# A change to a kernel

A Trainium2 kernel in raw Bass. Each change is traced through the code before it is run; then its result is given, and at the end why.

## The inputs

From the reference program:

~~~python
kernel_name = 'mk_prb_d1_jaxref_r8_b86ce2'
_drawn_inputs = setup_inputs
def setup_inputs(seed: int=0):
    np.random.seed(seed)
    _w = jnp.asarray
    def _L0_attn_setup():
        import jax, jax.numpy as jnp
        import numpy as np
        LN_EPS = 1e-05
        DENOM_EPS = 1e-06
        NUM_HEADS = 16
        def _layer_norm(x, gamma, beta):
            mu = jnp.mean(x, axis=-1, keepdims=True)
            var = jnp.mean(jnp.square(x - mu), axis=-1, keepdims=True)
            return (x - mu) * jax.lax.rsqrt(var + LN_EPS) * gamma + beta
        key = jax.random.key(seed)
        k1, k2, k3 = jax.random.split(key, 3)
        B, L, D = (4, 512, 128)
        x = jax.random.normal(k1, (B, L, D), dtype=jnp.float32)
        gamma = jnp.ones((D,), dtype=jnp.float32)
        beta = jnp.zeros((D,), dtype=jnp.float32)
        Wqkv = jax.random.normal(k2, (D, 3 * D), dtype=jnp.float32) / np.sqrt(D)
        Wout = jax.random.normal(k3, (D, D), dtype=jnp.float32) / np.sqrt(D)
        return {'x': x, 'gamma': gamma, 'beta': beta, 'Wqkv': Wqkv, 'Wout': Wout}
    _L0_attn_in = _L0_attn_setup()
    def _L0_ffn_setup():
        import jax, jax.numpy as jnp
        import numpy as np
        B, C, D = (2, 256, 128)
        I = 256
        E, K = (8, 2)
        CF = 1.25
        key = jax.random.key(seed)
        k1, k2, k3, k4 = jax.random.split(key, 4)
        scale = 0.02
        return {'hidden_states': jax.random.normal(k1, (B, C, D), jnp.float32), 'Wg': jax.random.normal(k2, (E, D), jnp.float32) * scale, 'W1': jax.random.normal(k3, (E, D, 2 * I), jnp.float32) * scale, 'W2': jax.random.normal(k4, (E, I, D), jnp.float32) * scale}
    _L0_ffn_in = _L0_ffn_setup()
    _d = {'L0_attn_x': _L0_attn_in['x'], 'L0_attn_gamma': _L0_attn_in['gamma'], 'L0_attn_beta': _L0_attn_in['beta'], 'L0_attn_Wqkv': _L0_attn_in['Wqkv'], 'L0_attn_Wout': _L0_attn_in['Wout'], 'L0_ffn_Wg': _L0_ffn_in['Wg'], 'L0_ffn_W1': _L0_ffn_in['W1'], 'L0_ffn_W2': _L0_ffn_in['W2']}
    _x0 = _d['L0_attn_x']
    _d['L0_attn_x'] = jax.random.normal(jax.random.fold_in(jax.random.key(seed), 1), (2, 1024, 128), dtype=_x0.dtype)
    del _x0
    return _d
def setup_inputs(seed=0):
    import zlib
    import numpy as np
    out = dict(_drawn_inputs(seed))
    spreads = {'L0_attn_gamma': (1.0, 0.6), 'L0_attn_beta': (0.0, 0.492)}
    factors = {'L0_ffn_Wg': 8.0, 'L0_ffn_W1': 8.0, 'L0_ffn_W2': 8.0}
    for name, (base, spread) in spreads.items():
        noise = np.random.default_rng([zlib.crc32(name.encode()), seed]).standard_normal(out[name].shape)
        drawn = base * np.exp(spread * noise) if base else spread * noise
        out[name] = jnp.asarray(drawn.astype(out[name].dtype))
    for name, factor in factors.items():
        out[name] = (out[name] * factor).astype(out[name].dtype)
    return out
~~~

## The kernel

This version passes the check below. Parts that the changes do not touch are left out, as marked.

~~~python
from contextlib import ExitStack
import concourse.bass as bass
from concourse import mybir
F32 = mybir.dt.float32
F32R = mybir.dt.float32r
F16 = mybir.dt.float16
BF16 = mybir.dt.bfloat16
I32 = mybir.dt.int32
ALU = mybir.AluOpType
ACT = mybir.ActivationFunctionType
AX = mybir.AxisListType
P = 128
LN_EPS = 1e-5
DENOM_EPS = 1e-6
HEADS = 16
TOP_K = 2
CAPACITY_FACTOR = 1.25
GROUP = 4
DENSE = 1
EARLY = 2
KV_LAG = 6
QUERIES_AT = {5: 0, 7: 1}
RESULTS_AT = 2
CHUNKS = ((0, 4), (4, 16))
BUSY = (0, 0, 0, 0)
W1_IN_QKV = {4: 1}
LOW_X_IN_QKV = {0: 2, 2: 3}
LOW_IN_QKV = {6: 1}
W1_IN_STEP = {(0, 1): 2, (2, 1): 3, (4, 0): 4, (6, 0): 5, (8, 0): 6, (10, 0): 7}
LOW_IN_STEP = {(1, 1): 2, (3, 1): 3, (5, 1): 4, (7, 1): 5, (9, 1): 6, (11, 1): 7}
SUMS_IN_STEP = {(1, 1): (("dense", 0),), (2, 1): (("first", 0), ("kept", 1)), (4, 1): (("first", 1), ("kept", 3)), (6, 1): (("first", 2), ("kept", 5)),
                (8, 1): (("first", 3), ("kept", 7)), (10, 1): (("early", 0),), (12, 1): (("early", 1),),
                (14, 1): (("choice", 0),), (15, 1): (("choice", 1), ("dense", 15))}
DROPPED = 16384.0
FIRST_PARTS = ((0, 2), (2, 3))
PARTS = ((0, 3), (3, 2))
LAST = 2
TOKEN, RANKS, GATES, ROW = 128, 129, 131, 136
def moe_attention_block(nc, x, gamma, beta, wqkv, wout, wg_t, w1, w2, out):
    B, L, D = x.shape
    N = B * L
    E, _, F2 = w1.shape
    F = F2 // 2
    T = N // P
    G = T // GROUP
    TB = L // P
    CAP = int(N * TOP_K * CAPACITY_FACTOR / E)
    ST = CAP // P
    R = E - DENSE
    RT = R * ST
    HD = D // HEADS
    FC = F // P
    QKV = 3 * D
    KVW = D + HEADS
    assert D == P and CAP % P == 0 and sum(n for _, n in PARTS) == ST == sum(n for _, n in FIRST_PARTS)
    assert N <= 2048 and FC == 2
    assert CHUNKS[-1][1] == T and all(t % GROUP == 0 for chunk in CHUNKS for t in chunk)
    assert TOKEN == D and DENSE == 1
    routed_steps = [(e, j0, nj) for e in range(DENSE, E) for j0, nj in (FIRST_PARTS if e == DENSE else PARTS)]
    all_token_steps = [(e, g * GROUP, GROUP, None) for e in range(DENSE) for g in range(G)]
    steps = [all_token_steps[EARLY]] + [(e, j0, nj, r) for r, (e, j0, nj) in enumerate(routed_steps)] \
        + all_token_steps[EARLY + 1:]
    S = len(steps)
    step_of_routed = [s for s in range(S) if steps[s][3] is not None]
    assert step_of_routed == list(range(1, S - 1))
    U = T // 2
    pieces = []
    for u in range(U + 2):
        pieces += ([("numerators", u)] if u < U else []) \
            + ([("transposes", u - 1)] if 0 <= u - 1 < U else []) \
            + ([("projection", u - 2)] if u >= 2 else [])
    pe_pieces = [("numerators", 0), ("numerators", 1)]
    for u in range(U + 2):
        pe_pieces += ([("numerators", u + 2)] if u + 2 < U else []) \
            + ([("transposes", u - 1)] if 0 <= u - 1 < U else []) \
            + ([("projection", u - 2)] if u >= 2 else [])
    sum_tiles, sums_with = [], {}
    def note_sum(name, tiles):
        sum_tiles.append(tiles)
        sums_with[name] = len(sum_tiles)
    for kind, u in pieces:
        if kind == "projection" and u % 2 == 0:
            note_sum((kind, u), (2 * u, 2 * u + 1))
    for s in range(S):
        for c in range(FC):
            for kind, i in SUMS_IN_STEP.get((s, c), ()):
# ... lines 87 to 90 left out
                elif kind == "choice":
                    for g in range(G):
                        note_sum((kind, i, g), tuple(range(g * GROUP, (g + 1) * GROUP)))
                else:
                    for j in range(GROUP):
                        note_sum((kind, i), ((all_token_steps if kind == "early" else steps)[i][1] + j,))
    for i in range(LAST):
        for g in range(G):
            note_sum(("last", i, g), tuple(range(g * GROUP, (g + 1) * GROUP)))
    def earlier_sum(index, tiles):
        return max([i + 1 for i in range(index) if set(sum_tiles[i]) & set(tiles)], default=0)
    def by_partition(ap):
        return ap.rearrange("b l d -> (b l) d").rearrange("(g p j) d -> p g j d", p=P, j=GROUP)
    x_tiles = by_partition(x)
    out_tiles = by_partition(out)
    x_slots = nc.dram_tensor("x_slots", [R * CAP + TOP_K * N, ROW], F32).ap()
    x_slots_tiles = x_slots[0:R * CAP, :].rearrange("(r p j) w -> p r j w", p=P, j=ST)
    spare = nc.dram_tensor("spare", [P, ROW], F32).ap()
    y_rows = nc.dram_tensor("y_rows", [TOP_K * N + 2 * CAP, D], F32).ap()
    y_last = [nc.dram_tensor(f"y_last{i}", [TOP_K * N + 2 * CAP, D], F32).ap() for i in range(LAST)]
    y_rows_tiles = y_rows[0:TOP_K * N, :].rearrange("(k p t) d -> p k t d", p=P, t=T)
    y_last_tiles = [y[0:N, :].rearrange("(p t) d -> p t d", p=P) for y in y_last]
    with ExitStack() as ctx:
        def sb(name, shape, dt=F32):
            return ctx.enter_context(nc.sbuf_tensor(name, shape, dt))
        def sem(name):
            return ctx.enter_context(nc.semaphore(name))
        xs = sb("xs", [P, T, D])
        acc = xs
        xa = sb("xa", [P, T, ROW])
        xn = xa[:, :, 0:D]
        xT_hi = sb("xT_hi", [P, N], F32R)
        xT_lo = sb("xT_lo", [P, N], F32R)
        w1_raw = sb("w1_raw", [P, E, F2])
        w1_hi = sb("w1_hi", [P, E, F2], F32R)
        w1_lo = sb("w1_lo", [P, E, F2], F32R)
# ... lines 127 to 143 left out
        rank = sb("rank", [P, T, E])
        vacant = sb("vacant", [P, 2, ST, ROW])
        zeros = sb("zeros", [P, D])
        spare_i = sb("spare_i", [P, 1], I32)
# ... lines 148 to 173 left out
        no_slot = sb("no_slot", [P, TOP_K, T])
        gate_dense = sb("gate_dense", [P, T])
        gate_part = sb("gate_part", [P, T])
        gate_pair = sb("gate_pair", [P, RT, TOP_K])
        gate_slot = sb("gate_slot", [P, RT])
        choice_row = sb("choice_row", [P, RT])
        target_i = sb("target_i", [P, RT], I32)
        rows = sb("rows", [P, RT, ROW])
        xg_hi = [sb(f"xg_hi{i}", [P, 3 * P], F32R) for i in range(2)]
        xg_lo = [sb(f"xg_lo{i}", [P, 3 * P], F32R) for i in range(2)]
        y_early = sb("y_early", [P, EARLY, GROUP * P])
        gelu = [sb(f"gelu{i}", [P, GROUP * P]) for i in range(2)]
        hid = [sb(f"hid{i}", [P, FC, GROUP * P]) for i in range(2)]
        pre = sb("pre", [P, T, 2 * D])
        wqkv_g, beta_cols = (pre[:, 0:2, :].rearrange("p t n -> p (t n)")[:, a:b] for a, b in ((0, QKV), (QKV, QKV + P)))
        xT = pre[:, T // 2:T, :].rearrange("p t n -> p (t n)")
        val = sb("val", [P, T, D + 2])
        expo = sb("expo", [P, T, 2 * D])
        qT = sb("qT", [P, N])
        state = [sb(f"state{b}", [P, KVW]) for b in range(B)]
        den = [sb(f"den{i}", [P, 2, HEADS]) for i in range(4)]
        den_inv = [sb(f"den_inv{i}", [P, 2, HEADS]) for i in range(2)]
        att = [sb(f"att{i}", [P, 2, D]) for i in range(2)]
        v_bias = [att[b][:, 0, :] for b in range(B)]
        attT = [sb(f"attT{i}", [P, 2 * P]) for i in range(2)]
        fetched = expo[:, :, :].rearrange("p (k h) c -> p k (h c)", k=2).rearrange("p k (t d) -> p k t d", d=D)
        fetched_last = (pre[:, 0:T // 2, :].rearrange("p t (h d) -> p (t h) d", d=D),
                        qT[:, :].rearrange("p (t d) -> p t d", d=D))
        bank_x = [ctx.enter_context(nc.psum_tensor(f"bank_x{i}", [P, 512], F32)) for i in range(2)]
        bank_h = [ctx.enter_context(nc.psum_tensor(f"bank_h{i}", [P, 512], F32)) for i in range(4)]
        bank_y = ctx.enter_context(nc.psum_tensor("bank_y", [P, 512], F32))
        bank_a = ctx.enter_context(nc.psum_tensor("bank_a", [P, 512], F32))
        logit_bank = [bank[:, 384:384 + (t1 - t0) * E].rearrange("p (t e) -> p t e", e=E)
                      for bank, (t0, t1) in zip((bank_y, bank_a), CHUNKS)]
        before_bank = [bank[:, 0:(t1 - t0) * E].rearrange("p (t e) -> p t e", e=E)
                       for bank, (t0, t1) in zip((bank_h[3], bank_y), CHUNKS)]
        numerator_bank = (bank_h[0], bank_h[1], bank_y, bank_a)
        kv_bank = (bank_y, bank_a)
        projection_bank = (bank_h[2], bank_h[3])
        down_bank = (bank_y, bank_a)
        x_in = [sem(f"x_in{g}") for g in range(G)]
        small_in = sem("small_in")
        w1_in = [sem(f"w1_in{i}") for i in range(E // 2)]
        w2_in = [sem(f"w2_in{i}") for i in range(2)]
        vacant_stored = sem("vacant_stored")
        zeros_stored = sem("zeros_stored")
        rows_out = sem("rows_out")
        rows_in = [sem(f"rows_in{e}") for e in range(R)]
        y_stored = [sem(f"y_stored{i}") for i in range(2)]
        y_last_stored = [sem(f"y_last_stored{i}") for i in range(LAST)]
        fetched_in = [[sem(f"fetched_in{k}_{g}") for g in range(G)] for k in range(TOP_K)]
        last_in = [[sem(f"last_in{i}_{g}") for g in range(G)] for i in range(LAST)]
        out_stored = sem("out_stored")
        busy_ready = sem("busy_ready")
        ident_ready = sem("ident_ready")
        vacant_ready = sem("vacant_ready")
        spare_stored = sem("spare_stored")
        zeros_ready = sem("zeros_ready")
        const_ready = sem("const_ready")
        pool_step = sem("pool_step")
        dve_step = sem("dve_step")
        eps_ready = sem("eps_ready")
        mv_ready = sem("mv_ready")
        std1_ready = sem("std1_ready")
        nmi_ready = sem("nmi_ready")
        xn_ready = sem("xn_ready")
        xn_act_ready = sem("xn_act_ready")
        xT_raw = sem("xT_raw")
        xT_hi_ready = sem("xT_hi_ready")
        xT_late_ready = sem("xT_late_ready")
        xT_ready = sem("xT_ready")
        beta_ready = sem("beta_ready")
        wqkv_hi_ready = sem("wqkv_hi_ready")
        wqkv_ready = sem("wqkv_ready")
        logits_ready = sem("logits_ready")
        w1_hi_ready = sem("w1_hi_ready")
        w1_lo_ready = sem("w1_lo_ready")
        gap_ready = sem("gap_ready")
        gap_exp_ready = sem("gap_exp_ready")
        assigned_ready = sem("assigned_ready")
        before_ready = sem("before_ready")
        slots_ready = sem("slots_ready")
        kept_ready = sem("kept_ready")
        gates_ready = sem("gates_ready")
        bias_raw = sem("bias_raw")
        bias_ready = sem("bias_ready")
        std_both_ready = sem("std_both_ready")
        qkv_raw = sem("qkv_raw")
        pre_ready = sem("pre_ready")
        val_ready = sem("val_ready")
        exp_ready = sem("exp_ready")
        qk_ready = sem("qk_ready")
        kv_added = sem("kv_added")
        qT_raw = sem("qT_raw")
        qT_ready = sem("qT_ready")
        state_ready = sem("state_ready")
        att_raw = sem("att_raw")
        den_ready = sem("den_ready")
        att_ready = sem("att_ready")
        attT_raw = sem("attT_raw")
        attT_ready = sem("attT_ready")
        proj_raw = sem("proj_raw")
        proj_kept = sem("proj_kept")
        early_up = sem("early_up")
        early_gelu = sem("early_gelu")
        early_hid = sem("early_hid")
        early_down = sem("early_down")
        early_y = sem("early_y")
        xg_raw = sem("xg_raw")
        xg_hi_ready = sem("xg_hi_ready")
        xg_lo_ready = sem("xg_lo_ready")
        gate_ready = sem("gate_ready")
        target_ready = sem("target_ready")
        up_done = sem("up_done")
        gelu_ready = sem("gelu_ready")
        hid_ready = sem("hid_ready")
        down_done = sem("down_done")
        y_evac = sem("y_evac")
        acc_added = sem("acc_added")
        block = ctx.enter_context(nc.Block())
        @block.sync
        def _(sp):
            for g in range(G):
                sp.dma_start(xs[:, g * GROUP:(g + 1) * GROUP, :],
                             x_tiles[:, g, :, :]).then_inc(x_in[g], 16)
            def load_w1(i):
                sp.dma_start(w1_raw[:, 2 * i:2 * i + 2, :],
                             w1[2 * i:2 * i + 2].rearrange("e p n -> p e n")).then_inc(w1_in[i], 16)
            load_w1(0)
            sp.wait_ge(vacant_ready, 2)
            for r in range(R):
                sp.dma_start(x_slots_tiles[:, r, :, :], vacant[:, r % 2, :, :]).then_inc(vacant_stored, 16)
            sp.dma_start(w2_sb[:, 0:2, :, :],
                         w2[0:2].rearrange("e (c p) d -> p e c d", p=P)).then_inc(w2_in[0], 16)
            for i in range(1, E // 2):
                load_w1(i)
            sp.dma_start(w2_sb[:, 2:E, :, :],
                         w2[2:E].rearrange("e (c p) d -> p e c d", p=P)).then_inc(w2_in[1], 16)
            sp.wait_ge(zeros_ready, 1)
            for k in range(TOP_K):
                sp.dma_start(y_rows_tiles[:, k, :, :],
                             zeros[:, :].unsqueeze(1).broadcast_to((P, T, D))).then_inc(zeros_stored, 16)
            for i in range(LAST):
                sp.dma_start(y_last_tiles[i][:, :, :],
                             zeros[:, :].unsqueeze(1).broadcast_to((P, T, D))).then_inc(zeros_stored, 16)
            sp.wait_ge(rows_out, 16 * TOP_K * T)
            for r in range(R):
                sp.dma_start(rows[:, r * ST:(r + 1) * ST, :], x_slots_tiles[:, r, :, :]).then_inc(rows_in[r], 16)
            for i in range(2):
                sp.wait_ge(y_stored[i], 16 * ST * len(range(i, R - LAST, 2)))
            for k in range(TOP_K):
                for g in range(G):
                    sp.dma_start(fetched[:, k, g * GROUP:(g + 1) * GROUP, :],
                                 y_rows_tiles[:, k, g * GROUP:(g + 1) * GROUP, :]).then_inc(fetched_in[k][g], 16)
            for i in range(LAST):
                sp.wait_ge(y_last_stored[i], 16 * ST)
                for g in range(G):
                    sp.dma_start(fetched_last[i + 2 - LAST][:, g * GROUP:(g + 1) * GROUP, :],
                                 y_last_tiles[i][:, g * GROUP:(g + 1) * GROUP, :]).then_inc(last_in[i][g], 16)
            for g in range(G):
                sp.wait_ge(acc_added, sums_with["last", LAST - 1, g])
                sp.dma_start(out_tiles[:, g, :, :],
                             acc[:, g * GROUP:(g + 1) * GROUP, :]).then_inc(out_stored, 16)
            sp.wait_ge(out_stored, 16 * G)
        @block.gpsimd
        def _(pool):
            count = [0]
            def link(ins):
                count[0] += 1
                ins.then_inc(pool_step, 1)
                pool.wait_ge(pool_step, count[0])
            link(nc.gpsimd.memset(ident[:], 0.0))
            nc.gpsimd.affine_select(out=ident[:], in_=ident[:], compare_op=ALU.not_equal, fill=1.0,
                                    base=0, pattern=[[-1, P]], channel_multiplier=1).then_inc(ident_ready, 1)
            link(nc.gpsimd.memset(vacant[:], 0.0))
            for i in range(2):
                nc.gpsimd.iota(vacant[:, i, :, TOKEN:TOKEN + 1], pattern=[[P, ST], [0, 1]], base=TOP_K * N + i * CAP,
                               channel_multiplier=1, allow_small_or_imprecise_dtypes=True).then_inc(vacant_ready, 1)
            link(nc.gpsimd.iota(spare_i[:], pattern=[[0, 1]], base=0, channel_multiplier=1))
            link(nc.gpsimd.memset(xa[:, :, D:ROW], 0.0))
            nc.gpsimd.iota(xa[:, :, TOKEN:TOKEN + 1], pattern=[[1, T], [0, 1]], base=0,
                           channel_multiplier=T, allow_small_or_imprecise_dtypes=True)
            nc.gpsimd.memset(zeros[:], 0.0).then_inc(zeros_ready, 1)
            link(nc.gpsimd.memset(earlier[:], 1.0))
            nc.gpsimd.affine_select(out=earlier[:], in_=earlier[:], compare_op=ALU.is_gt, fill=0.0,
                                    base=0, pattern=[[1, P]], channel_multiplier=-1)
            nc.gpsimd.memset(ones_bf[:], 1.0)
            link(nc.gpsimd.memset(same[:], 0.0))
            nc.gpsimd.affine_select(out=same[:], in_=same[:], compare_op=ALU.not_equal, fill=1.0,
                                    base=0, pattern=[[-1, P]], channel_multiplier=1)
            nc.gpsimd.iota(rank[:], pattern=[[0, T], [-1, E]], base=E, channel_multiplier=0,
                           allow_small_or_imprecise_dtypes=True)
            nc.gpsimd.iota(no_slot[:], pattern=[[N, TOP_K], [P, T]], base=R * CAP, channel_multiplier=1,
                           allow_small_or_imprecise_dtypes=True)
            link(nc.gpsimd.memset(first_slot[:], DROPPED))
            nc.gpsimd.iota(first_slot[:, :, DENSE:E], pattern=[[0, T], [CAP, R]], base=0,
                           channel_multiplier=0, allow_small_or_imprecise_dtypes=True).then_inc(const_ready, 1)
            link(nc.gpsimd.memset(head_cols[:], 1.0))
            link(nc.gpsimd.affine_select(out=head_cols[:], in_=head_cols[:], compare_op=ALU.is_ge, fill=0.0,
                                         base=0, pattern=[[-HD, HEADS]], channel_multiplier=1))
            link(nc.gpsimd.affine_select(out=head_cols[:], in_=head_cols[:], compare_op=ALU.is_ge, fill=0.0,
                                         base=HD - 1, pattern=[[HD, HEADS]], channel_multiplier=-1))
# ... lines 376 to 382 left out
            for h, (t0, t1) in enumerate(CHUNKS):
# ... lines 384 to 386 left out
                for k in range(TOP_K):
                    for t in range(t0, t1):
                        nc.gpsimd.indirect_dma_start(
                            x_slots, bass.IndirectOffsetOnAxis(ap=slot_i[:, k, t:t + 1], axis=0), xa[:, t, :], None,
                        ).then_inc(rows_out, 16)
            pool.wait_ge(zeros_stored, 16 * (TOP_K + LAST))
            for r in range(R):
                last = r - (R - LAST)
                if 2 <= r and last < 0:
                    pool.wait_ge(y_stored[r % 2], 16 * ST * (r // 2))
                pool.wait_ge(target_ready, r + 1)
                for n in range(r * ST, (r + 1) * ST):
                    pool.wait_ge(y_evac, n + 1)
                    nc.gpsimd.indirect_dma_start(
                        y_rows if last < 0 else y_last[last],
                        bass.IndirectOffsetOnAxis(ap=target_i[:, n:n + 1], axis=0), rows[:, n, 0:D], None,
                    ).then_inc(y_stored[r % 2] if last < 0 else y_last_stored[last], 16)
        @block.scalar
        def _(act):
            act.dma_start(wqkv_sb[:, :], wqkv).then_inc(small_in, 16)
            act.dma_start(wg_sb[:, :], wg_t).then_inc(small_in, 16)
            act.dma_start(gamma_sb[:, :], gamma).then_inc(small_in, 16)
            act.dma_start(beta_sb[:, :], beta).then_inc(small_in, 16)
            act.dma_start(wout_sb[:, :], wout).then_inc(small_in, 16)
            def root(g0, g1):
                act.wait_ge(mv_ready, g1)
                nc.scalar.activation(std1[:, g0 * GROUP:g1 * GROUP], mv[:, g0 * GROUP:g1 * GROUP, 1],
                                     ACT.Sqrt, bias=eps[:, 0:1]).then_inc(std1_ready, g1 - g0)
            def normalise(g):
                act.wait_ge(nmi_ready, g + 1)
                for t in range(g * GROUP + (2 if g < 2 else 0), (g + 1) * GROUP):
                    ins = nc.scalar.activation(xn[:, t, :], xs[:, t, :], ACT.Identity, scale=inv1[:, t:t + 1],
                                               bias=nmi[:, t:t + 1])
                ins.then_inc(xn_act_ready, 1)
            def transposed(g):
                act.wait_ge(xT_raw, g + 1)
                nc.scalar.activation(xT[:, g * 512:(g + 1) * 512], bank_x[g % 2][:, :],
                                     ACT.Copy).then_inc(xT_ready, 1)
            def upper_transposed(g):
                act.wait_ge(xT_ready, g + 1)
                nc.scalar.activation(xT_hi[:, g * 512:(g + 1) * 512], xT[:, g * 512:(g + 1) * 512],
                                     ACT.Copy).then_inc(xT_hi_ready, 1)
            def upper_w1(e):
                act.wait_ge(w1_in[e // 2], 16)
                nc.scalar.activation(w1_hi[:, e, :], w1_raw[:, e, :], ACT.Copy).then_inc(w1_hi_ready, 1)
            act.wait_ge(eps_ready, 1)
            nc.scalar.activation(unused[:, 0:1], eps[:, :], ACT.Sqrt)
            def early_gelus(i, c):
                act.wait_ge(early_up, FC * i + c + 1)
                if i >= 1:
                    act.wait_ge(early_hid, FC * (i - 1) + c + 1)
                nc.scalar.activation(gelu[c][:, :], bank_h[2 * c][:, :], ACT.Gelu).then_inc(early_gelu, 1)
            def gap_power(h):
                t0, t1 = CHUNKS[h]
                act.wait_ge(gap_ready, h + 1)
                nc.scalar.activation(gap_exp[:, t0:t1], gap[:, t0:t1], ACT.Exp).then_inc(gap_exp_ready, 1)
            root(0, 1)
            normalise(0)
            root(1, 2)
            transposed(0)
            normalise(1)
            upper_w1(0)
            root(2, G)
            nc.scalar.activation(std_both[:, :], mv[:, :, 1], ACT.Sqrt, bias=eps_squared[:, 0:1],
                                 scale=1.0 + LN_EPS).then_inc(std_both_ready, 1)
            nc.scalar.activation(unused[:, 1:2], eps[:, :], ACT.Exp)
            transposed(1)
            gap_power(0)
            normalise(2)
            normalise(3)
            transposed(2)
            upper_transposed(0)
            transposed(3)
            upper_transposed(1)
            early_gelus(0, 0)
            act.wait_ge(small_in, 16 * 5)
            nc.scalar.activation(wqkv_g, wqkv_sb[:, :], ACT.Copy, scale=gamma_sb[:, 0:1])
            early_gelus(0, 1)
            gap_power(1)
            nc.scalar.activation(wqkv_hi[:, :], wqkv_sb[:, :], ACT.Copy, scale=gamma_sb[:, 0:1]).then_inc(wqkv_hi_ready, 1)
            act.wait_ge(bias_raw, 1)
            nc.scalar.activation(bias[:, 0:2 * D], bank_x[1][:, 0:2 * D], ACT.Copy, bias=1.0)
            nc.scalar.activation(bias[:, 2 * D:QKV], bank_x[1][:, 2 * D:QKV], ACT.Copy).then_inc(bias_ready, 1)
            upper_transposed(2)
            nc.scalar.activation(unused[:, 2:3], eps[:, :], ACT.Gelu)
            early_gelus(1, 0)
# ... lines 473 to 475 left out
            def scaled_values(t):
                nc.scalar.activation(val[:, t, 0:D], bank_h[t % 4][:, 2 * D:QKV], ACT.Copy,
                                     scale=inv2[:, t:t + 1]).then_inc(val_ready, 1)
            def early_evacuate(i):
                act.wait_ge(early_down, i + 1)
                nc.scalar.activation(y_early[:, i, :], bank_x[i][:, :], ACT.Copy).then_inc(early_y, 1)
            def queries_transposed(g):
                act.wait_ge(qT_raw, g + 1)
                nc.scalar.activation(qT[:, g * 512:(g + 1) * 512], bank_x[g % 2][:, :],
                                     ACT.Copy).then_inc(qT_ready, 1)
            def attention_piece(kind, u):
                if kind == "numerators":
                    act.wait_ge(att_raw, u + 1)
                    if u >= 4:
                        act.wait_ge(att_ready, u - 3)
                    both = numerator_bank[u % 4][:, 0:2 * KVW].rearrange("p (t c) -> p t c", t=2)
                    nc.scalar.activation(den[u % 4][:, :, :], both[:, :, D:KVW], ACT.Copy,
                                         bias=DENOM_EPS).then_inc(den_ready, 1)
                elif kind == "transposes":
                    act.wait_ge(attT_raw, u + 1)
                    if u >= 2:
                        act.wait_ge(proj_raw, u - 1)
                    nc.scalar.activation(attT[u % 2][:, :], bank_x[1][:, 0:2 * P],
                                         ACT.Copy).then_inc(attT_ready, 1)
                elif u % 2 == 1:
                    act.wait_ge(proj_raw, u + 1)
                    nc.scalar.activation(val[:, 2 * u:2 * u + 2, 0:D],
                                         projection_bank[1][:, 0:2 * D].rearrange("p (t d) -> p t d", t=2),
                                         ACT.Copy).then_inc(proj_kept, 1)
# ... lines 505 to 517 left out
                    queries_transposed(QUERIES_AT[u])
            queries_transposed(G - 2)
            attention_piece("numerators", 0)
            queries_transposed(G - 1)
            def split_rows(s):
                r = steps[s][3]
                cols = steps[s][2] * P
                act.wait_ge(xg_raw, r + 1)
                if r >= 2:
                    act.wait_ge(up_done, FC * (step_of_routed[r - 2] + 1))
                nc.scalar.activation(xg_hi[r % 2][:, 0:cols], bank_x[0][:, 0:cols],
                                     ACT.Copy).then_inc(xg_hi_ready, 1)
            def evacuate(s):
                e, j0, nj, _ = steps[s]
                act.wait_ge(gate_ready, e - DENSE + 1)
                act.wait_ge(down_done, s + 1)
                for j in range(nj):
                    n = (e - DENSE) * ST + j0 + j
                    nc.scalar.activation(rows[:, n, 0:D], down_bank[s % 2][:, j * D:(j + 1) * D], ACT.Copy,
                                         scale=gate_slot[:, n:n + 1]).then_inc(y_evac, 1)
            for piece in pieces[1:]:
                attention_piece(*piece)
            nc.scalar.activation(unused[:, 2:3], eps[:, :], ACT.Gelu)
            for s in range(S):
                cols = steps[s][2] * P
                if s == S - 1:
                    evacuate(s - 1)
                for c in range(FC):
                    i = FC * s + c
                    act.wait_ge(up_done, i + 1)
                    if i >= 2:
                        act.wait_ge(hid_ready, i - 1)
                    nc.scalar.activation(gelu[i % 2][:, 0:cols], bank_h[2 * c][:, 0:cols],
                                         ACT.Gelu).then_inc(gelu_ready, 1)
                    if (s, c) in W1_IN_STEP:
                        upper_w1(W1_IN_STEP[s, c])
                    if s == 2 and c == 0:
                        evacuate(1)
                    if c == (1 if s == 0 else 0) and s + 1 < S and steps[s + 1][3] is not None:
                        split_rows(s + 1)
                if 3 <= s < S - 1:
                    evacuate(s - 1)
        @block.vector
        def _(dve):
            count = [0]
            def link(ins):
                count[0] += 1
                ins.then_inc(dve_step, 1)
                dve.wait_ge(dve_step, count[0])
            nc.vector.memset(busy[:], 0.0).then_inc(busy_ready, 1)
            nc.vector.memset(eps_squared[:], LN_EPS * LN_EPS)
            nc.vector.memset(eps[:], LN_EPS).then_inc(eps_ready, 1)
            nc.vector.memset(minus_one[:], -1.0)
            nc.vector.memset(val[:, :, D:D + 2], 1.0)
            def sums_of_squares(g):
                dve.wait_ge(x_in[g], 16)
                for t in range(g * GROUP, (g + 1) * GROUP):
                    ins = nc.vector.bn_stats(stats[:, t, :], xs[:, t, :])
                link(ins)
            def moments(g):
                for t in range(g * GROUP, (g + 1) * GROUP):
                    ins = nc.vector.bn_aggr(mv[:, t, :], stats[:, t, :])
                ins.then_inc(mv_ready, 1)
            def inverse(g0, g1):
                t0, t1 = g0 * GROUP, g1 * GROUP
                dve.wait_ge(std1_ready, g1)
                link(nc.vector.reciprocal(inv1[:, t0:t1], std1[:, t0:t1]))
                nc.vector.scalar_tensor_tensor(nmi[:, t0:t1], mv[:, t0:t1, 0], -1.0, inv1[:, t0:t1],
                                               ALU.mult, ALU.mult).then_inc(nmi_ready, g1 - g0)
            def normalise(g):
                for t in range(g * GROUP, g * GROUP + 2):
                    ins = nc.vector.tensor_scalar(xn[:, t, :], xs[:, t, :], mv[:, t, 0:1], inv1[:, t:t + 1],
                                                  ALU.subtract, ALU.mult)
                ins.then_inc(xn_ready, 1)
            sums_of_squares(0)
            moments(0)
            sums_of_squares(1)
            inverse(0, 1)
            normalise(0)
            moments(1)
            sums_of_squares(2)
            inverse(1, 2)
            normalise(1)
            moments(2)
            sums_of_squares(3)
            moments(3)
            def of_chunk(ap, h):
                return ap[:, CHUNKS[h][0]:CHUNKS[h][1]]
            def over_experts(ap, h):
                return ap.unsqueeze(2).broadcast_to((P, CHUNKS[h][1] - CHUNKS[h][0], E))
# ... lines 608 to 628 left out
            def gates(h):
                first, second = of_chunk(xa, h)[:, :, GATES], of_chunk(xa, h)[:, :, GATES + 1]
                dve.wait_ge(gap_exp_ready, h + 1)
                link(nc.vector.tensor_scalar(of_chunk(gate_sum, h), of_chunk(gap_exp, h), 1.0, None, ALU.add))
                link(nc.vector.reciprocal(first, of_chunk(gate_sum, h)))
                nc.vector.tensor_tensor(second, first, of_chunk(gap_exp, h), ALU.mult).then_inc(gates_ready, 1)
# ... lines 635 to 649 left out
            def lower_transposed(g):
                dve.wait_ge(xT_hi_ready, g + 1)
                nc.vector.tensor_tensor(xT_lo[:, g * 512:(g + 1) * 512], xT[:, g * 512:(g + 1) * 512],
                                        xT_hi[:, g * 512:(g + 1) * 512].bitcast(F32),
                                        ALU.subtract).then_inc(xT_late_ready, 1)
            def lower_w1(e):
                dve.wait_ge(w1_hi_ready, e + 1)
                nc.vector.tensor_tensor(w1_lo[:, e, :], w1_raw[:, e, :], w1_hi[:, e, :].bitcast(F32),
                                        ALU.subtract).then_inc(w1_lo_ready, 1)
            def early_hidden(i, c):
                dve.wait_ge(early_gelu, FC * i + c + 1)
                nc.vector.tensor_tensor(hid[i % 2][:, c, :], gelu[c][:, :], bank_h[2 * c + 1][:, :],
                                        ALU.mult).then_inc(early_hid, 1)
# ... lines 663 to 685 left out
            def queries_keys(t):
                dve.wait_ge(qkv_raw, t + 1)
                nc.vector.scalar_tensor_tensor(pre[:, t, :], bank_h[t % 4][:, 0:2 * D], inv2[:, t:t + 1],
                                               bias[:, 0:2 * D], ALU.mult, ALU.add).then_inc(pre_ready, 1)
            def state_of(b):
                dve.wait_ge(const_ready, 2)
                dve.wait_ge(kv_added, b + 1)
                kv = kv_bank[b][:, 0:D + 2]
                link(nc.vector.tensor_scalar(v_bias[b], bias[:, 2 * D:QKV], kv[:, D:D + 1], None, ALU.mult))
                link(nc.vector.tensor_tensor(v_bias[b], v_bias[b], kv[:, 0:D], ALU.add))
                nc.vector.tensor_tensor(state[b][:, 0:D], v_bias[b], head_block[:, :], ALU.mult)
                nc.vector.tensor_scalar(state[b][:, D:KVW], head_cols[:, :], kv[:, D:D + 1], None,
                                        ALU.mult).then_inc(state_ready, 1)
            def elu(u):
                dve.wait_ge(exp_ready, u + 1)
                nc.vector.scalar_tensor_tensor(pre[:, 2 * u:2 * u + 2, :], expo[:, 2 * u:2 * u + 2, :], 1.0,
                                               pre[:, 2 * u:2 * u + 2, :], ALU.min, ALU.max).then_inc(qk_ready, 1)
# ... lines 703 to 715 left out
            def before_sum(tiles):
                if earlier_sum(sums[0], tiles):
                    dve.wait_ge(acc_added, earlier_sum(sums[0], tiles))
                sums[0] += 1
            def add_rows(name, g, arrived, came):
                group = slice(g * GROUP, (g + 1) * GROUP)
                dve.wait_ge(arrived, 16)
                before_sum(tuple(range(g * GROUP, (g + 1) * GROUP)))
                nc.vector.tensor_tensor(acc[:, group, :], acc[:, group, :], came[:, group, :],
                                        ALU.add).then_inc(acc_added, 1)
            def attention_piece(kind, u):
                if kind == "numerators":
                    dve.wait_ge(den_ready, u + 1)
                    both = numerator_bank[u % 4][:, 0:2 * KVW].rearrange("p (t c) -> p t c", t=2)
                    link(nc.vector.reciprocal(den_inv[u % 2][:, :, :], den[u % 4][:, :, :]))
                    if u >= 2:
                        dve.wait_ge(attT_raw, u - 1)
                    nc.vector.tensor_tensor(
                        att[u % 2][:, :, :].rearrange("p t (h c) -> p t h c", h=HEADS),
                        both[:, :, 0:D].rearrange("p t (h c) -> p t h c", h=HEADS),
                        den_inv[u % 2][:, :, :].unsqueeze(3).broadcast_to((P, 2, HEADS, HD)), ALU.mult).then_inc(att_ready, 1)
                elif kind == "projection" and u % 2 == 0:
                    dve.wait_ge(proj_raw, u + 1)
                    before_sum((2 * u, 2 * u + 1))
                    nc.vector.tensor_tensor(acc[:, 2 * u:2 * u + 2, :], acc[:, 2 * u:2 * u + 2, :],
                                            projection_bank[u % 2][:, 0:2 * D].rearrange("p (t d) -> p t d", t=2),
                                            ALU.add).then_inc(acc_added, 1)
            def add_kept(u):
                dve.wait_ge(proj_kept, (u + 1) // 2)
                before_sum((2 * u, 2 * u + 1))
                nc.vector.tensor_tensor(acc[:, 2 * u:2 * u + 2, :], acc[:, 2 * u:2 * u + 2, :],
                                        val[:, 2 * u:2 * u + 2, 0:D], ALU.add).then_inc(acc_added, 1)
            def add_first(g):
                group = slice(g * GROUP, (g + 1) * GROUP)
                dve.wait_ge(xn_act_ready, g + 1)
                before_sum(tuple(range(g * GROUP, (g + 1) * GROUP)))
                nc.vector.tensor_tensor(acc[:, group, :], acc[:, group, :], xn[:, group, :],
                                        ALU.add).then_inc(acc_added, 1)
            def dense_gates():
                link(nc.vector.tensor_tensor(gate_dense[:, :], chosen[:, 0, :, 0], xa[:, :, GATES], ALU.mult))
                link(nc.vector.tensor_tensor(gate_part[:, :], chosen[:, 1, :, 0], xa[:, :, GATES + 1], ALU.mult))
                link(nc.vector.tensor_tensor(gate_dense[:, :], gate_dense[:, :], gate_part[:, :], ALU.add))
                link(nc.vector.tensor_tensor(gate_dense[:, :], gate_dense[:, :], kept[:, :], ALU.mult))
            def add_early(i):
                _, t0, nt, _ = all_token_steps[i]
                dve.wait_ge(early_y, i + 1)
                for j in range(nt):
                    before_sum((t0 + j,))
                    nc.vector.scalar_tensor_tensor(
                        acc[:, t0 + j, :], y_early[:, i, j * D:(j + 1) * D], gate_dense[:, t0 + j:t0 + j + 1],
                        acc[:, t0 + j, :], ALU.mult, ALU.add).then_inc(acc_added, 1)
            def split_rows(s):
                r = steps[s][3]
                cols = steps[s][2] * P
                dve.wait_ge(xg_hi_ready, r + 1)
                nc.vector.tensor_tensor(xg_lo[r % 2][:, 0:cols], bank_x[0][:, 0:cols],
                                        xg_hi[r % 2][:, 0:cols].bitcast(F32),
                                        ALU.subtract).then_inc(xg_lo_ready, 1)
            def slot_targets(e):
                tiles = slice((e - DENSE) * ST, (e - DENSE + 1) * ST)
                if e < E - LAST:
                    link(nc.vector.tensor_scalar(choice_row[:, tiles], rows[:, tiles, RANKS + 1], float(E - e), float(N),
                                                 ALU.is_equal, ALU.mult))
                    ins = nc.vector.tensor_tensor(target_i[:, tiles], choice_row[:, tiles], rows[:, tiles, TOKEN], ALU.add)
                else:
                    ins = nc.vector.tensor_copy(target_i[:, tiles], rows[:, tiles, TOKEN])
                ins.then_inc(target_ready, 1)
            def slot_gates(e):
                first = (e - DENSE) * ST
                dve.wait_ge(rows_in[e - DENSE], 16)
                link(nc.vector.scalar_tensor_tensor(
                    gate_pair[:, first:first + ST, :], rows[:, first:first + ST, RANKS:RANKS + TOP_K], float(E - e),
                    rows[:, first:first + ST, GATES:GATES + TOP_K], ALU.is_equal, ALU.mult))
                nc.vector.tensor_reduce(gate_slot[:, first:first + ST], gate_pair[:, first:first + ST, :],
                                        AX.X, ALU.add).then_inc(gate_ready, 1)
            def add_dense(s):
                _, t0, nt, _ = steps[s]
                dve.wait_ge(down_done, s + 1)
                for j in range(nt):
                    before_sum((t0 + j,))
                    nc.vector.scalar_tensor_tensor(
                        acc[:, t0 + j, :], down_bank[s % 2][:, j * D:(j + 1) * D],
                        gate_dense[:, t0 + j:t0 + j + 1], acc[:, t0 + j, :], ALU.mult, ALU.add).then_inc(acc_added, 1)
            attention_piece(*pieces[0])
            state_of(1)
            for piece in pieces[1:]:
                attention_piece(*piece)
            for s in range(S):
                cols = steps[s][2] * P
                for c in range(FC):
# ... lines 806 to 809 left out
                    nc.vector.tensor_tensor(hid[s % 2][:, c, 0:cols], gelu[i % 2][:, 0:cols],
                                            bank_h[2 * c + 1][:, 0:cols], ALU.mult).then_inc(hid_ready, 1)
                    if c == (1 if s == 0 else 0) and s + 1 < S and steps[s + 1][3] is not None:
                        split_rows(s + 1)
                        if steps[s + 1][1] == 0:
# ... lines 815 to 818 left out
                    for kind, n in SUMS_IN_STEP.get((s, c), ()):
# ... lines 820 to 825 left out
                        elif kind == "dense":
                            if n == 0:
                                dense_gates()
                            add_dense(n)
                        else:
                            for g in range(G):
                                add_rows(("choice", n, g), g, fetched_in[n][g], fetched[:, n, :, :])
            for i in range(LAST):
                for g in range(G):
                    add_rows(("last", i, g), g, last_in[i][g], fetched_last[i + 2 - LAST])
        @block.tensor
        def _(pe):
            def product(dst, halves):
                (a_hi, a_lo), (b_hi, b_lo) = halves
                nc.tensor.matmul(dst, a_lo, b_hi, start=True, stop=False)
                nc.tensor.matmul(dst, a_hi, b_lo, start=False, stop=False)
                return nc.tensor.matmul(dst, a_hi, b_hi, start=False, stop=True)
            def x_halves(t):
                return xT_hi[:, t * P:(t + 1) * P], xT_lo[:, t * P:(t + 1) * P]
# ... lines 845 to 854 left out
            def logits_group(g):
                pe.wait_ge(xT_ready, g + 1)
                h = [t0 <= g * GROUP < t1 for t0, t1 in CHUNKS].index(True)
                t0, t1 = CHUNKS[h]
                for t in range(g * GROUP, (g + 1) * GROUP):
                    ins = nc.tensor.matmul(logit_bank[h][:, t - t0, :], xT[:, t * P:(t + 1) * P], wg_sb[:, :],
                                           start=True, stop=True)
                if (g + 1) * GROUP == t1:
                    ins.then_inc(logits_ready, 1)
# ... lines 864 to 884 left out
            def stay_busy(n):
                for _ in range(n):
                    nc.tensor.matmul(bank_h[2][:, :], busy[:, 0:P], busy[:, :], start=True, stop=True)
# ... lines 888 to 898 left out
            def wait_halves(g):
                pe.wait_ge(xT_late_ready, g + 1)
            def qkv_tile(t):
                wait_halves(t // GROUP)
                if t >= 4:
                    pe.wait_ge(val_ready, t - 3)
                elif t % 2 == 0:
                    pe.wait_ge(early_gelu, FC + t // 2 + 1)
                    pe.wait_ge(early_hid, FC + t // 2 + 1)
                product(bank_h[t % 4][:, 0:QKV], (x_halves(t), (wqkv_hi[:, :], wqkv_lo[:, :]))).then_inc(qkv_raw, 1)
# ... lines 909 to 963 left out
            def queries(g):
                if g >= 2:
                    pe.wait_ge(qT_ready, g - 1)
                else:
                    pe.wait_ge(early_y, EARLY)
                for j in range(GROUP):
# ... lines 970 to 981 left out
            def attention_piece(kind, u):
                if kind == "numerators":
                    if u == 0:
                        pe.wait_ge(state_ready, 1)
                        pe.wait_ge(val_ready, T)
                    elif u == 3:
                        pe.wait_ge(state_ready, 2)
                    pe.wait_ge(qT_ready, u // 2 + 1)
                    if u >= 4:
                        pe.wait_ge(att_ready, u - 3)
                    for i in range(2):
                        t = 2 * u + i
                        ins = nc.tensor.matmul(numerator_bank[u % 4][:, i * KVW:(i + 1) * KVW], qT[:, t * P:(t + 1) * P],
                                               state[t // TB][:, :], start=True, stop=True)
                    ins.then_inc(att_raw, 1)
                elif kind == "transposes":
                    pe.wait_ge(att_ready, u + 1)
                    if u >= 1:
                        pe.wait_ge(attT_ready, u)
                    else:
                        pe.wait_ge(qT_ready, G)
                    for i in range(2):
                        ins = nc.tensor.transpose(bank_x[1][:, i * P:(i + 1) * P], att[u % 2][:, i, :], ident[:, :])
                    ins.then_inc(attT_raw, 1)
                else:
                    pe.wait_ge(attT_ready, u + 1)
                    if u >= 2 and u % 2 == 0:
                        pe.wait_ge(acc_added, sums_with["projection", u - 2])
                    elif u >= 2:
                        pe.wait_ge(proj_kept, (u - 1) // 2)
                    else:
                        pe.wait_ge(val_ready, T)
                    for i in range(2):
                        ins = nc.tensor.matmul(projection_bank[u % 2][:, i * D:(i + 1) * D], attT[u % 2][:, i * P:(i + 1) * P],
                                               wout_sb[:, :], start=True, stop=True)
                    ins.then_inc(proj_raw, 1)
# ... lines 1018 to 1023 left out
            def transpose_slots(s):
                e, j0, nj, r = steps[s]
                if j0 == 0:
                    pe.wait_ge(rows_in[e - DENSE], 16)
                if r >= 1:
                    pe.wait_ge(xg_lo_ready, r)
                else:
                    pe.wait_ge(qT_ready, G)
                for j in range(nj):
                    n = (e - DENSE) * ST + j0 + j
                    ins = nc.tensor.transpose(bank_x[0][:, j * P:(j + 1) * P], rows[:, n, 0:D], ident[:, :])
                ins.then_inc(xg_raw, 1)
            def up(s):
                e, j0, nj, r = steps[s]
                cols = nj * P
                if r is None:
                    right = xT_hi[:, j0 * P:j0 * P + cols], xT_lo[:, j0 * P:j0 * P + cols]
                else:
                    pe.wait_ge(xg_lo_ready, r + 1)
                    right = xg_hi[r % 2][:, 0:cols], xg_lo[r % 2][:, 0:cols]
                if e >= 1:
                    pe.wait_ge(w1_lo_ready, e + 1)
                for c in range(FC):
                    if c == 1 and s >= 1 and s + 1 < S and steps[s + 1][3] is not None:
                        if s == 2:
                            down(1)
                        transpose_slots(s + 1)
                    if s >= 1:
                        pe.wait_ge(gelu_ready, FC * (s - 1) + c + 1)
                        pe.wait_ge(hid_ready, FC * (s - 1) + c + 1)
                    elif c == 0:
                        pe.wait_ge(att_ready, U)
                    elif c == 1:
                        pe.wait_ge(acc_added, sums_with["projection", U - 2])
                        pe.wait_ge(proj_kept, U // 2)
                    for i, first in enumerate((c * P, F + c * P)):
                        left = w1_hi[:, e, first:first + P], w1_lo[:, e, first:first + P]
                        ins = product(bank_h[2 * c + i][:, 0:cols], (left, right))
                        if i == 1:
                            ins.then_inc(up_done, 1)
            def down(s):
                e, _, nj, _ = steps[s]
                pe.wait_ge(hid_ready, FC * (s + 1))
                if s >= 3:
                    pe.wait_ge(y_evac, (steps[s - 2][0] - DENSE) * ST + steps[s - 2][1] + steps[s - 2][2])
                elif s == 2:
                    pe.wait_ge(acc_added, sums_with["dense", 0])
                else:
                    pe.wait_ge(att_ready, U)
                pe.wait_ge(w2_in[min(e // 2, 1)], 16)
                for j in range(nj):
                    for c in range(FC):
                        ins = nc.tensor.matmul(down_bank[s % 2][:, j * D:(j + 1) * D], hid[s % 2][:, c, j * P:(j + 1) * P],
                                               w2_sb[:, e, c, :], start=(c == 0), stop=(c == FC - 1))
                ins.then_inc(down_done, 1)
            for piece in pe_pieces[2:]:
                attention_piece(*piece)
            up(0)
            transpose_slots(1)
            down(0)
            for s in range(1, S):
                if s == S - 1:
                    down(s - 1)
                up(s)
                if 3 <= s < S - 1:
                    down(s - 1)
            down(S - 1)
def kernel(L0_attn_x, L0_attn_gamma, L0_attn_beta, L0_attn_Wqkv, L0_attn_Wout, L0_ffn_Wg, L0_ffn_W1, L0_ffn_W2):
    import numpy as np
    import concourse.bacc as bacc
    from concourse.bass_utils import run_bass_kernel_spmd
    laid_out = {
        "x": L0_attn_x,
        "gamma": np.asarray(L0_attn_gamma).reshape(-1, 1),
        "beta": np.asarray(L0_attn_beta).reshape(-1, 1),
        "wqkv": L0_attn_Wqkv,
        "wout": L0_attn_Wout,
        "wg_t": np.asarray(L0_ffn_Wg).T,
        "w1": L0_ffn_W1,
        "w2": L0_ffn_W2,
    }
    nc = bacc.Bacc("TRN2", target_bir_lowering=False, num_devices=1)
    arrays, args = {}, []
    for name, a in laid_out.items():
        a = np.ascontiguousarray(a)
        arrays[f"in_{name}"] = a
        args.append(nc.dram_tensor(f"in_{name}", a.shape, mybir.dt.from_np(a.dtype), kind="ExternalInput").ap())
    shape = np.asarray(L0_attn_x).shape
    args.append(nc.dram_tensor("out_block", shape, F32, kind="ExternalOutput").ap())
    moe_attention_block(nc, *args)
    r = run_bass_kernel_spmd(nc, [arrays], core_ids=[0])
    return r.results[0]["out_block"]
~~~

## The check

Each version is built for the chip and then run in the instruction-level simulator with its race detector on. The run must end, and the outputs must be finite and agree with the reference within bounds. A version can fail by a data race, a semaphore race, a deadlock, NaN or inf, wrong values, a read of memory that it has not written, or a refusal by the build. The simulator fills memory that was never written with NaN and refuses most reads of bytes that still belong to an earlier tile.

## Change 1, to the kernel above

~~~diff
--- before.py
+++ after.py
@@ -299,12 +299,15 @@
             def load_w1(i):
                 sp.dma_start(w1_raw[:, 2 * i:2 * i + 2, :],
                              w1[2 * i:2 * i + 2].rearrange("e p n -> p e n")).then_inc(w1_in[i], 16)
-            load_w1(0)
+            def load_w1_of(e):
+                sp.dma_start(w1_raw[:, e, :], w1[e]).then_inc(w1_in[e // 2], 16)
+            load_w1_of(0)
             sp.wait_ge(vacant_ready, 2)
             for r in range(R):
                 sp.dma_start(x_slots_tiles[:, r, :, :], vacant[:, r % 2, :, :]).then_inc(vacant_stored, 16)
             sp.dma_start(w2_sb[:, 0:2, :, :],
                          w2[0:2].rearrange("e (c p) d -> p e c d", p=P)).then_inc(w2_in[0], 16)
+            load_w1_of(1)
             for i in range(1, E // 2):
                 load_w1(i)
             sp.dma_start(w2_sb[:, 2:E, :, :],
@@ -327,10 +330,10 @@
                                  y_rows_tiles[:, k, g * GROUP:(g + 1) * GROUP, :]).then_inc(fetched_in[k][g], 16)
             for i in range(LAST):
                 sp.wait_ge(y_last_stored[i], 16 * ST)
-                for g in range(G):
+                for g in range(0, G, 2 if i == LAST - 1 else 1):
                     sp.dma_start(fetched_last[i + 2 - LAST][:, g * GROUP:(g + 1) * GROUP, :],
                                  y_last_tiles[i][:, g * GROUP:(g + 1) * GROUP, :]).then_inc(last_in[i][g], 16)
-            for g in range(G):
+            for g in range(0, G, 2):
                 sp.wait_ge(acc_added, sums_with["last", LAST - 1, g])
                 sp.dma_start(out_tiles[:, g, :, :],
                              acc[:, g * GROUP:(g + 1) * GROUP, :]).then_inc(out_stored, 16)
@@ -427,7 +430,7 @@
                 nc.scalar.activation(xT_hi[:, g * 512:(g + 1) * 512], xT[:, g * 512:(g + 1) * 512],
                                      ACT.Copy).then_inc(xT_hi_ready, 1)
             def upper_w1(e):
-                act.wait_ge(w1_in[e // 2], 16)
+                act.wait_ge(w1_in[e // 2], 32 if e == 1 else 16)
                 nc.scalar.activation(w1_hi[:, e, :], w1_raw[:, e, :], ACT.Copy).then_inc(w1_hi_ready, 1)
             act.wait_ge(eps_ready, 1)
             nc.scalar.activation(unused[:, 0:1], eps[:, :], ACT.Sqrt)
@@ -557,6 +560,13 @@
                         split_rows(s + 1)
                 if 3 <= s < S - 1:
                     evacuate(s - 1)
+            act.wait_ge(y_last_stored[LAST - 1], 16 * ST)
+            for g in range(1, G, 2):
+                act.dma_start(fetched_last[1][:, g * GROUP:(g + 1) * GROUP, :],
+                              y_last_tiles[LAST - 1][:, g * GROUP:(g + 1) * GROUP, :]).then_inc(last_in[LAST - 1][g], 16)
+            for g in range(1, G, 2):
+                act.wait_ge(acc_added, sums_with["last", LAST - 1, g])
+                act.dma_start(out_tiles[:, g, :, :], acc[:, g * GROUP:(g + 1) * GROUP, :]).then_inc(out_stored, 16)
         @block.vector
         def _(dve):
             count = [0]
@@ -1079,8 +1089,8 @@
             for piece in pe_pieces[2:]:
                 attention_piece(*piece)
             up(0)
+            down(0)
             transpose_slots(1)
-            down(0)
             for s in range(1, S):
                 if s == S - 1:
                     down(s - 1)
~~~

### Trace

1. Hunks in order.
   - H1: SP's `load_w1(0)` splits into `load_w1_of(0)`, before the vacant stores, and `load_w1_of(1)`, after the first w2 load. Both write `w1_raw` and increment `w1_in[0]`.
   - H2: SP's last fetch with `i == LAST - 1` takes only g = 0, 2, and its output stores take only g = 0, 2.
   - H3: `upper_w1(e)` waits 32 for e = 1, otherwise 16, on `w1_in[e // 2]`.
   - H4: ACT gains a tail: a wait on `y_last_stored[1]`, fetches for g = 1, 3 into `fetched_last[1]` (`qT`), waits on `acc_added`, and stores for g = 1, 3 that increment `out_stored`.
   - H5: PE runs `down(0)` before `transpose_slots(1)` (`down_bank[0]` = `bank_y`; `bank_x[0]`).

2. Sizes. N = 2048, T = 16, G = 4, E = 8, R = 7, CAP = 640, ST = 5, U = 8, S = 1 + 14 + 1 = 16, F2 = 512. No allocation changes.

3. H1, shapes and coverage. `w1_raw[:, e, :]` is [128, 512] and `w1[e]` is [128, 512], so the operands match. The loop `range(1, E // 2)` loads pairs 2-3, 4-5 and 6-7, and experts 0 and 1 come from the new calls. Every expert is loaded once.

4. H1 with H3, semaphore values. `w1_in[0]` used to get one DMA worth 16. Now it gets 16 from expert 0's DMA and 16 from expert 1's, 32 in total. The waits in printed code are `upper_w1(0)` at 16 and `upper_w1(1)` at 32. The 32 is the whole total, so it means both DMAs have landed. For e = 2..7 the semaphores are `w1_in[1..3]`, each with one DMA of 16, and the wait stays 16.

5. Can the 16 in `upper_w1(0)` be met by a mixture? SP issues expert 0's DMA, then `sp.wait_ge(vacant_ready, 2)`, seven vacant stores, the w2 load, then expert 1's DMA. The only wait between the two is on `vacant_ready`, raised by two iotas on Pool. Those iotas wait on Pool's own `pool_step`, and nothing there depends on ACT. SP does not wait on `w1_in[0]` or `w1_hi_ready`. So no edge runs from the completion of expert 0's DMA, or from ACT's wait, to the issue of expert 1's DMA.

6. When does ACT reach that wait? The order is `root(0, 1)`, `normalise(0)`, `root(1, 2)`, `transposed(0)`, `normalise(1)`, `upper_w1(0)`. That needs x groups 0 and 1, their statistics and the first PE transposes, so expert 1's DMA can be issued before, during or after it. Its increments are concurrent with the wait.

7. Does use of one SP queue order the completions? The Trainium skill's "DMA: Bandwidth & Descriptors" says completion is not FIFO per issuing engine. Each of up to 16 SDMA engines posts its own +1, and two DMAs in flight on one semaphore can satisfy a lower threshold while the earlier one is incomplete. Example: 12 engines finished with expert 0, and 4 of them also finished with expert 1, give 12 + 4 = 16. ACT would then read `w1_raw[:, 0, :]` while partitions of it are still unwritten. The wait at 16 can be met by different increments, which is a semaphore race.

8. Does the kernel use the same form elsewhere without a guard? `small_in` takes five DMAs and the printed wait is 16 * 5, the total. `y_stored[r % 2]` takes several rounds, but Pool issues `pool.wait_ge(y_stored[r % 2], 16 * ST * (r // 2))` before each new round, so an earlier round is complete before its semaphore rises again. `x_in`, `rows_in` and `fetched_in` have one semaphore per transfer. The new pair has no such guard.

9. Data side of the same place. `lower_w1(0)` reads `w1_raw[:, 0, :]` after `w1_hi_ready`, which ACT raises after its own read. It inherits the weak wait and adds no separate cause. Expert 1's DMA writes other bytes than expert 0's, so there is no overlap between the two writes.

10. H2 and H4, coverage. For i = 0 SP fetches g = 0..3. For i = 1 SP fetches 0, 2 and ACT fetches 1, 3. `fetched_last[i + 2 - LAST]` with LAST = 2 gives index 1, the same `qT` view as ACT's `fetched_last[1]`. Each `last_in[1][g]` gets one increment of 16, and DVE's `add_rows` waits 16.

11. ACT's fetch into `qT`: is the old content finished with, and are the source rows ready? ACT waits `y_last_stored[1]` at 80 = 16 * 5, the full total of five scatters. Those follow `y_evac`, which follows `down_done`. PE's numerator matmuls that read `qT` are followed by `att_ready` at U before `up(0)`. The zero fill of `y_last` precedes Pool's scatter through `zeros_stored` at 64. The reads and overwrites are ordered.

12. Can the ACT tail hang? `evacuate(14)` is issued at s = 15 before its gelus, so all 35 `y_evac` increments come before the tail. Pool's scatters need `target_ready` and `y_evac`, neither of which follows the tail. DVE's last sums for g = 1, 3 need the ACT fetches, which ACT issues before its `acc_added` waits. No cycle exists.

13. Output stores. SP waits for sums g = 0, 2 and ACT for g = 1, 3. `acc_added` rises only from DVE, in queue order, so each threshold names a definite sum. Four stores give 64, which matches `sp.wait_ge(out_stored, 16 * G)`. That is the full total, so the mixture of two queues is harmless.

14. H5. `down(0)` waits `hid_ready` 2, `att_ready` 8 and `w2_in[0]` 16. ACT issues both gelus of step 0 before `split_rows(1)`, since that call sits at c == 1 after the gelu. DVE issues both `hid` multiplies before its `split_rows(1)`. Neither value needs `xg_raw`. Lines 806 to 809 and 815 to 818 are left out and are not judged. `transpose_slots(1)` then waits `rows_in[0]` and `qT_ready` 4, and raises `xg_raw` before `up(1)` needs `xg_lo_ready` 1. `bank_y` and `bank_x[0]` are separate banks, and the last numerators in `bank_y` (u = 6) are covered by `att_ready` 8. The swap only alters timing.

15. Weighing. The tail on ACT, the output split and the PE swap all close. What stays open is `act.wait_ge(w1_in[0], 16)` against two unordered DMAs on `w1_in[0]`. The missing edge exists on every schedule, so a race detector should meet it early, at or near `upper_w1(0)`. An actual stale read would need particular timing and ranks below it. The forecast is a semaphore race on `w1_in[0]`.

Verdict before the run: it fails with a semaphore race (chance of passing: 9 in 100).

### Result

The version failed with a semaphore race.

~~~text
SemaphoreRace: Activation (I-426) waits for semaphore $105 w1_in0 >= 16, which can be met by SP (I-56) (incremented it to 16) and also by SP (I-66) (incremented it to 32): on hardware the wait may pass after either.
~~~

## Trying a fix

Step 7 found it: I-426 is the wait for 16 in `upper_w1(0)`, and I-56 and I-66 are SP's loads of experts 0 and 1 on `w1_in0`, semaphore $105. Expert 1's load needs a semaphore of its own; this keeps the split and its issue order.

~~~diff
--- before.py
+++ after.py
@@ -215,4 +215,5 @@
         small_in = sem("small_in")
         w1_in = [sem(f"w1_in{i}") for i in range(E // 2)]
+        w1_one_in = sem("w1_one_in")
         w2_in = [sem(f"w2_in{i}") for i in range(2)]
         vacant_stored = sem("vacant_stored")
@@ -301,5 +302,5 @@
                              w1[2 * i:2 * i + 2].rearrange("e p n -> p e n")).then_inc(w1_in[i], 16)
             def load_w1_of(e):
-                sp.dma_start(w1_raw[:, e, :], w1[e]).then_inc(w1_in[e // 2], 16)
+                sp.dma_start(w1_raw[:, e, :], w1[e]).then_inc(w1_one_in if e == 1 else w1_in[e // 2], 16)
             load_w1_of(0)
             sp.wait_ge(vacant_ready, 2)
@@ -431,5 +432,5 @@
                                      ACT.Copy).then_inc(xT_hi_ready, 1)
             def upper_w1(e):
-                act.wait_ge(w1_in[e // 2], 32 if e == 1 else 16)
+                act.wait_ge(w1_one_in if e == 1 else w1_in[e // 2], 16)
                 nc.scalar.activation(w1_hi[:, e, :], w1_raw[:, e, :], ACT.Copy).then_inc(w1_hi_ready, 1)
             act.wait_ge(eps_ready, 1)
~~~

`w1_in[0]` and `w1_one_in` now each receive 16 from exactly one DMA, and each wait asks for that total. No other printed line waits on `w1_in`. The risks are one more semaphore against the limit, a left-out wait for 32 on `w1_in[0]`, and a fault in the ACT tail or the PE swap that the first message hid. Those parts have complete counts and ordered waits, so a pass is likely. Chance of passing: 90 in 100.

The patched version passed the check.

The run confirms that one semaphore per load removes the race; the patched version was not run on a chip. The patch cures the fault: `upper_w1(0)` now waits for the full total of one DMA. It adds no wait and gives up no overlap, only one more semaphore, and the split load stays. The printed code shows no other place to mend. The ACT tail and the PE swap passed along with it, but no run tested either alone.

## Why change 1 failed

The deciding rule is in the Trainium skill's "DMA: Bandwidth & Descriptors": only the full increment of a DMA says that its data has landed, and a later DMA on the same semaphore can fill the count. Before the change one DMA from `load_w1(0)` filled both experts, so 16 was the whole total. A chip can read part of `w1_raw[:, 0, :]` before it lands, although the seven stores and the w2 load issued in between probably make that rare, which is not measured.

The trace in hindsight. The forecast was right. Steps 5 to 7 decided it, and they hold: no edge from ACT's wait, or from the completion of expert 0's DMA, to the issue of expert 1's DMA, then increments of both DMAs mixing below the total. Recounted for the failing version: 32 in total on `w1_in[0]`, 35 `y_evac` increments, 80 on `y_last_stored[1]`, 64 on `out_stored`. The failing run says nothing about steps 10 to 14, but the patched version keeps the ACT tail, the split stores and `down(0)` before `transpose_slots(1)`, so the simulator accepts them there. Step 14 set aside left-out vector lines; the pass covers them in the simulator only. The trace named no second fault, and none showed.

To carry over. When one DMA is split into two that keep its semaphore, check every wait below the new total, and look for an edge that keeps the second DMA from being issued until that wait has passed or until the first DMA has completed. Either edge is enough; a shared issuing queue is neither.
